# A change to a kernel

A Trainium2 kernel in raw Bass. Each change is traced through the code before it is run; then its result is given, and at the end why.

## The inputs

From the reference program:

~~~python
kernel_name = 'mk_flamingo_gated_d1_seqx_r4_20d72e'
~~~

The reference program's inputs, by name, type and shape:

~~~text
x: float32 [8, 512, 256]
ctx_1024: float32 [8, 64, 256]
mask_Bx1xSxS2_if1: int32 [8, 1, 512, 64]
g_xattn: float32 [1]
g_ffn: float32 [1]
L0_xattn_Wq: float32 [256, 256]
L0_xattn_bq: float32 [256]
L0_xattn_Wo: float32 [256, 256]
L0_xattn_bo: float32 [256]
L0_ffn_kernel: bfloat16 [256, 256]
L0_ffn_input_scale: float32 [1]
L0_ffn_kernel_scale: float32 [1]
L0_ffn_bias: bfloat16 [256]
~~~

## The kernel

This version passes the check below. Parts that the changes do not touch are left out, as marked.

~~~python
from contextlib import ExitStack
import numpy as np
import concourse.bass as bass
from concourse import mybir
ALU = mybir.AluOpType
ACT = mybir.ActivationFunctionType
AX_X = mybir.AxisListType.X
F32 = mybir.dt.float32
F32R = mybir.dt.float32r
BF16 = mybir.dt.bfloat16
FP8 = mybir.dt.float8e4
I32 = mybir.dt.int32
P = 128
MASKED = -(2.0 ** 100)
EPS = 1e-5
FP8_MAX = 240.0
# ... lines 17 to 20 left out
    ident = np.eye(P, dtype=np.float32)
    own_head = (row[:, None] // DK == np.arange(P // DK)[None, :]).astype(np.float32)
    own_half = ((np.arange(D)[None, :] // DK) % 2 == row[:, None] // KEYS).astype(np.float32)
    den = np.zeros((P, 2, 2, 2, 8), np.float32)
# ... lines 25 to 37 left out
def build(nc, x, mask, mask_t, ctx_t, ctx_v, wq_t, bq_col, bq_row, wo_t, bo_row, gates, w_ffn, s_in, s_k, bias_row,
          const_f32, const_b16, out):
    B, S, D = x.shape
    KEYS = mask.shape[2]
    H = 16
    DK = D // H
    TILES = S // P
    HALVES = D // P
    HPH = P // DK
    GROUPS = 4
    SHIFT_ROWS = KEYS + 2 * H
    PAIR = 2 * DK
    STACK = 3 * PAIR
    PAIRS_PER_HALF = P // PAIR
    BO_ROWS = 96
    STAGED = 16 * 3 * PAIRS_PER_HALF
    assert (S, D, KEYS, DK, HALVES) == (512, 256, 64, 16, 2) and B % 2 == 0
    with ExitStack() as ctx:
        def sb(name, shape, dt=F32):
            return ctx.enter_context(nc.sbuf_tensor(name, shape, dt))
        def sem(name):
            return ctx.enter_context(nc.semaphore(name))
        cf = sb("cf", [P, P + HPH + D + 64 + 2])
        ident = cf[:, 0:P]
# ... lines 62 to 65 left out
        cb = sb("cb", [P, P + 8 * P + P], BF16)
        ident_b = cb[:, 0:P]
        shift_w = cb[:, P:9 * P].rearrange("p (g c) -> p g c", g=8)
        ones_b = cb[:, 9 * P:10 * P]
        wq = sb("wq", [P, HALVES, D])
        wq_hi = sb("wq_hi", [P, HALVES, D], F32R)
        wq_lo = sb("wq_lo", [P, HALVES, D], F32R)
        wo = sb("wo", [P, HALVES, D])
        wo_hi = sb("wo_hi", [P, HALVES, D], F32R)
        wo_lo = sb("wo_lo", [P, HALVES, D], F32R)
        bq = sb("bq", [P, HALVES])
        bq_line = sb("bq_line", [1, D])
        ones_line = sb("ones_line", [1, P])
        bo_rest = sb("bo_rest", [BO_ROWS, D])
        bo_part = [sb(f"bo_part{n}", [BO_ROWS, D], BF16) for n in range(2)]
        bo_rows = sb("bo_rows", [BO_ROWS, D], BF16)
# ... lines 82 to 88 stand in the diff
        wf_q = sb("wf_q", [P, HALVES, D], BF16)
        bias_b = sb("bias_b", [P, D], BF16)
        ctxT = sb("ctxT", [P, HALVES, B * KEYS])
        kT = sb("kT", [P, HALVES, B * KEYS])
        kT_hi = sb("kT_hi", [P, HALVES, B * KEYS], F32R)
        kT_lo = sb("kT_lo", [P, HALVES, B * KEYS], F32R)
        k_stack = sb("k_stack", [STACK, HALVES, PAIRS_PER_HALF, B * KEYS], F32R)
        minus_half = sb("minus_half", [P, TILES])
        x_all = sb("x_all", [P, B, TILES, D])
        mask_i = [sb(f"mask_i{p}", [P, TILES, KEYS], I32) for p in range(2)]
        mask_ti = [sb(f"mask_ti{p}", [KEYS, S], I32) for p in range(2)]
        ctx2 = [sb(f"ctx2{p}", [P, HALVES, P]) for p in range(2)]
        stats = sb("stats", [P, TILES, 6])
        mv = sb("mv", [P, TILES, 2])
        vare = sb("vare", [P, TILES])
        rstd = sb("rstd", [P, TILES])
# ... lines 105 to 120 left out
        pv = [sb(f"pv{p}", [P, HALVES, S]) for p in range(2)]
        den = sb("den", [P, S])
        rden = sb("rden", [P, TILES * H])
        rden_x = sb("rden_x", [P, TILES, HALVES, P])
        att = sb("att", [P, HALVES, S])
        att_hi = sb("att_hi", [P, HALVES, S], F32R)
        att_lo = sb("att_lo", [P, HALVES, S], F32R)
        wf_f, wf_c = (att[:, m].rearrange("p (k d) -> p k d", k=HALVES) for m in range(2))
        wf_e = pv[1][:, 0].rearrange("p (k d) -> p k d", k=HALVES)
        stats2 = sb("stats2", [P, TILES, 6])
        mv2 = sb("mv2", [P, TILES, 2])
        vare2 = sb("vare2", [P, TILES])
        rstd2 = sb("rstd2", [P, TILES])
        u = sb("u", [P, TILES, D], BF16)
        u8 = sb("u8", [P, HALVES, S], FP8)
        y = sb("y", [P, TILES, D], BF16)
        yb = sb("yb", [P, TILES, D], BF16)
        score = [ctx.enter_context(nc.psum_tensor(f"score{s}", [P, 2 * S], F32)) for s in range(2)]
        pv_ps = ctx.enter_context(nc.psum_tensor("pv_ps", [P, S], F32))
        den_ps = ctx.enter_context(nc.psum_tensor("den_ps", [P, S], F32))
        front_ps = ctx.enter_context(nc.psum_tensor("front_ps", [P, S], F32))
# ... lines 142 to 147 stand in the diff
        x_rest_loaded = sem("x_rest_loaded")
        m_loaded = [sem(f"m_loaded{p}") for p in range(2)]
        wqhi_ready = sem("wqhi_ready")
        wqlo_ready = sem("wqlo_ready")
        wohi_ready = sem("wohi_ready")
        wolo_ready = sem("wolo_ready")
        tanh_ready = sem("tanh_ready")
# ... lines 155 to 157 left out
        scales_ready = sem("scales_ready")
        wfq_ready = sem("wfq_ready")
        wf_step = sem("wf_step")
        kt_done = sem("kt_done")
        kt_ready = sem("kt_ready")
        kthi_ready = sem("kthi_ready")
        ktlo_ready = sem("ktlo_ready")
        k_staged = sem("k_staged")
# ... lines 166 to 191 left out
        shift_ready = sem("shift_ready")
        b_done = sem("b_done")
        exp_done = sem("exp_done")
        pv_done = sem("pv_done")
        pv_copied = sem("pv_copied")
        den_copied = sem("den_copied")
        dent_done = sem("dent_done")
        rden_ready = sem("rden_ready")
        rdenx_ready = sem("rdenx_ready")
        rdent_done = sem("rdent_done")
        att_ready = sem("att_ready")
        atthi_ready = sem("atthi_ready")
        attlo_ready = sem("attlo_ready")
        wo_done = sem("wo_done")
        x1_ready = sem("x1_ready")
        stats2_done = sem("stats2_done")
        mv2_done = sem("mv2_done")
        vare2_done = sem("vare2_done")
        rstd2_done = sem("rstd2_done")
        u_ready = sem("u_ready")
        ut_done = sem("ut_done")
        u8_ready = sem("u8_ready")
        y_done = sem("y_done")
        y_ready = sem("y_ready")
# ... lines 216 to 222 stand in the diff
                eng.wait_ge(s, n)
        def wait_all(eng, first, *rest):
            rest = [(s, n) for s, n in rest if not (isinstance(n, int) and n <= 0)]
            for _, n in rest:
                if not isinstance(n, int):
# ... lines 228 to 231 left out
        def all_iterations(eng, iteration):
            def plain(i):
                iteration(i, i % 2, ahead=i + 2 < B, front=0 <= i + 1 < B, current=0 <= i < B, rear=0 <= i - 1 < B,
                          tail=i - 2 >= 0)
            for i in range(-2, 2):
                plain(i)
# ... lines 238 to 244 stand in the diff
        block = ctx.enter_context(nc.Block())
        @block.sync
        def _(sp):
            def batch_loads(b, p):
# ... lines 249 to 256 stand in the diff
            def stack_q(f):
                wait(sp, b_done, 4 * f)
                wait(sp, qhi_ready, 2 * f + 2)
                wait(sp, qlo_ready, 2 * f + 2)
                stack(q_stack, (q_hi, q_lo, q_hi), q_staged)
            def next_loads(b, k, p):
                wait_all(sp, (c_loaded, 16 * C_LOADS), (m_loaded[p], 48 * k), (mb_ready, b - 1), (mt_ready, b - 1),
# ... lines 264 to 288 stand in the diff
                if load:
                    next_loads(i + 3, half + 1, h)
            iteration(-1, 0, 0, load=True)
            iteration(0, 0, 1, load=True)
            with sp.Fori(0, (B - 4) // 2) as k:
                for h in range(2):
# ... lines 295 to 300 stand in the diff
            pool.memset(ones_line[:], 1.0)
            pool.memset(bo_rows[:], 0.0).then_inc(half_ready, 1)
            pool.wait_ge(half_ready, 1)
            def mask_bias(f, p):
                wait_all(pool, (half_ready, 1), (m_loaded[p], masks_of(f, p)),
                         (a_done, 4 * f))
                pool.tensor_scalar(mbias[:], mask_i[p][:], 0.0, MASKED, ALU.is_equal, ALU.mult).then_inc(mb_ready, 1)
            def mask_bias_by_key(e, p):
                wait_all(pool, (half_ready, 1), (m_loaded[p], masks_of(e, p)),
                         (b_done, 4 * e - 4))
                pool.tensor_scalar(shift[p][0:KEYS, :], mask_ti[p][:], 0.0, MASKED, ALU.is_equal,
                                   ALU.mult).then_inc(mt_ready, 1)
            def inverse_deviation(b, agg, first, result, first_done, result_done, agg_done, free):
                wait_all(pool, (half_ready, 1), (agg_done, b + 1),
                         (free, b))
                pool.tensor_scalar(first[:], agg[:, :, 1], EPS, None, ALU.add).then_inc(first_done, 1)
                wait(pool, first_done, b + 1)
                pool.tensor_tensor(result[:], first[:], minus_half[:], ALU.pow).then_inc(result_done, 1)
            def block_keys(f):
# ... lines 320 to 327 left out
                ins.then_inc(khi_ready, 1)
            def q_low(f, m):
                wait(pool, qhi_ready, 2 * f + m + 1)
                wait(pool, q_staged, STAGED * f)
                pool.tensor_tensor(q_lo[:, m], qf[:, m], q_hi[:, m].bitcast(F32), ALU.subtract).then_inc(qlo_ready, 1)
            def att_low(r, m):
                wait(pool, atthi_ready, 2 * r + m + 1)
                pool.tensor_tensor(att_lo[:, m], att[:, m], att_hi[:, m].bitcast(F32), ALU.subtract).then_inc(attlo_ready, 1)
            def split_bo():
                pool.wait_ge(w_loaded, 16 * W_LOADS)
                for n in range(2):
                    pool.tensor_copy(bo_part[n][:], bo_rest[:]).then_inc(bo_step, 1)
                    pool.wait_ge(bo_step, 2 * n + 1)
                    pool.tensor_tensor(bo_rest[:], bo_rest[:], bo_part[n][:], ALU.subtract).then_inc(bo_step, 1)
                    pool.wait_ge(bo_step, 2 * n + 2)
                for n, part in enumerate((bo_part[0], bo_part[1], bo_rest)):
# ... lines 344 to 350 stand in the diff
                    inverse_deviation(t, mv2, vare2, rstd2, vare2_done, rstd2_done, mv2_done, u_ready)
# ... lines 352 to 357 stand in the diff
                    q_low(f, 0)
                    q_low(f, 1)
                if ahead:
                    mask_bias_by_key(e, pc)
# ... lines 362 to 376 stand in the diff
                wait(act, zt_done, 2 * f + m + 1)
                wait(act, q_done, 2 * f)
                nc.scalar.activation(z_hi[:, m], front_ps[:, :], ACT.Copy).then_inc(zhi_ready, 1)
            def q_high(f, m):
# ... lines 381 to 383 left out
                nc.scalar.activation(q_hi[:, m], qf[:, m], ACT.Copy).then_inc(qhi_ready, 1)
            def exp(c, g):
                wait(act, b_done, 4 * c + g + 1)
                wait(act, pv_done, 4 * c + g - 3)
                nc.scalar.activation(probs[:, 2 * g:2 * g + 2], score[g % 2][:, :].rearrange("p (a s) -> p a s", a=2),
                                     ACT.Exp, scale=float(DK) ** -0.5).then_inc(exp_done, 1)
            def key_pairs(f, p):
                if isinstance(f, int) and f == 0:
                    act.wait_ge(k_staged, STAGED)
# ... lines 393 to 399 left out
            def den_copy(c):
                wait(act, pv_done, 4 * c + 4)
                wait(act, dent_done, c)
                nc.scalar.activation(den[:], den_ps[:, :], ACT.Copy).then_inc(den_copied, 1)
            def spread_reciprocals(r):
                wait(act, rden_ready, r + 1)
                nc.scalar.activation(rden_x[:].rearrange("p t m (h e) -> p (t m h) e", e=DK),
                                     rden[:].unsqueeze(2).broadcast_to((P, TILES * H, DK)),
                                     ACT.Copy).then_inc(rdenx_ready, 1)
            def u_quantise(t):
                wait_all(act, (scales_ready, 1), (ut_done, t + 1))
                nc.scalar.activation(u8[:], rear_b.rearrange("p (m s) -> p m s", m=HALVES), ACT.Copy,
                                     scale=sc[:, 3:4], saturate=False).then_inc(u8_ready, 1)
            def shift_copy(f, p):
                wait(act, nmt_done, f + 1)
                wait(act, b_done, 4 * f - 4)
                nc.scalar.activation(shift[p][KEYS:SHIFT_ROWS, :], front_b[KEYS:SHIFT_ROWS, 0:S],
                                     ACT.Copy).then_inc(shift_ready, 1)
            def pv_copy(c, p, m):
                wait(act, pv_done, 4 * c + 2 * m + 2)
                wait(act, att_ready, 2 * c - 2)
                nc.scalar.activation(pv[p][:, m], pv_ps[:, :], ACT.Copy).then_inc(pv_copied, 1)
# ... lines 422 to 439 stand in the diff
                    exp(c, 0)
                    exp(c, 1)
                if front:
                    z_high(f, 1)
                if rear:
                    spread_reciprocals(r)
                if current:
                    exp(c, 2)
                if tail:
                    u_quantise(t)
# ... lines 450 to 453 left out
                if tail:
                    y_scale(t, 0)
# ... lines 456 to 459 left out
                if tail:
                    y_scale(t, 1)
                if front:
                    key_pairs(f, pf)
# ... lines 464 to 466 left out
                if rear:
                    att_high(r, 0)
                    att_high(r, 1)
                if front:
# ... lines 471 to 480 stand in the diff
                dve.wait_ge(wqhi_ready, 1)
                nc.vector.tensor_tensor(wq_lo[:], wq[:], wq_hi[:].bitcast(F32), ALU.subtract).then_inc(wqlo_ready, 1)
                for m in range(HALVES):
                    dve.wait_ge(kt_done, m + 1)
                    nc.vector.tensor_scalar(kT[:, m], score[0][:, m * S:(m + 1) * S], bq[:, m:m + 1], None,
                                            ALU.add).then_inc(kt_ready, 1)
# ... lines 487 to 523 stand in the diff
                    ins = nc.vector.bn_stats(st[:, n], x_all[:, bass.ds(b, 1), n].rearrange("p a d -> p (a d)"))
                ins.then_inc(first_done, 1)
                wait_all(dve, (x_loaded[0], 16), (first_done, b + 1))
                for n in range(TILES):
                    ins = nc.vector.bn_aggr(agg[:, n], st[:, n])
                ins.then_inc(second_done, 1)
            def first_stats(e):
                if isinstance(e, int) and e < 2:
                    dve.wait_ge(x_loaded[e], 16)
                else:
                    dve.wait_ge(x_rest_loaded, 16)
                layer_norm_stats(e, stats, mv, stats_done, mv_done)
            def first_norm(e):
                wait(dve, rstd_done, e + 1)
                wait(dve, zt_done, 2 * e)
                for n in range(TILES):
                    ins = nc.vector.tensor_scalar(z[:, n], x_all[:, bass.ds(e, 1), n].rearrange("p a d -> p (a d)"),
                                                  mv[:, n, 0:1], rstd[:, n:n + 1], ALU.subtract, ALU.mult)
                ins.then_inc(z_ready, 1)
# ... lines 543 to 551 left out
            def q_float(f, m):
# ... lines 553 to 555 left out
                nc.vector.scalar_tensor_tensor(qf[:, m], front_ps[:, :], bq[:, m:m + 1], flag[:], ALU.add,
                                               ALU.mult).then_inc(qf_ready, 1)
            def block_values(f, p):
                wait(dve, v_done, f + 1)
                wait(dve, pv_done, 4 * f - 4)
                nc.vector.tensor_tensor(v_blk[p][:], front_ps[:, 0:D], own_half, ALU.mult).then_inc(vblk_ready, 1)
            def row_max(f, n):
                wait(dve, a_done, 4 * f + n + 1)
                nc.vector.tensor_reduce(negmax[:, n], score[n % 2][:, :].rearrange("p (h j) -> p h j", h=H), AX_X,
                                        ALU.max, negate=True).then_inc(max_done, 1)
            def split_max(f):
                wait(dve, max_done, 4 * f + 4)
                wait(dve, nmt_done, f)
                nc.vector.tensor_copy(negmax_b[:, :, 0], negmax[:]).then_inc(nmhi_ready, 1)
# ... lines 570 to 590 stand in the diff
                for n in range(TILES):
                    ins = nc.vector.tensor_scalar(u[:, n], x_all[:, bass.ds(t, 1), n].rearrange("p a d -> p (a d)"),
                                                  mv2[:, n, 0:1], rstd2[:, n:n + 1], ALU.subtract, ALU.mult)
                ins.then_inc(u_ready, 1)
            def add_bias(t, h):
                wait(dve, y_ready, 2 * t + h + 1)
                nc.vector.tensor_tensor(yb[:, 2 * h:2 * h + 2], y[:, 2 * h:2 * h + 2],
                                        bias_b[:].unsqueeze(1).broadcast_to((P, 2, D)), ALU.add).then_inc(yb_ready, 1)
            def output(t, h):
                wait(dve, yb_ready, 2 * t + h + 1)
                xb = x_all[:, bass.ds(t, 1), 2 * h:2 * h + 2].rearrange("p a t d -> p (a t d)")
                nc.vector.scalar_tensor_tensor(xb, yb[:, 2 * h:2 * h + 2].rearrange("p t d -> p (t d)"), tgate[:, 1:2],
                                               xb, ALU.mult, ALU.add).then_inc(out_ready, 1)
# ... lines 604 to 632 stand in the diff
                if front:
                    block_values(f, pf)
                if tail:
# ... lines 636 to 643 stand in the diff
                if ahead:
                    unmasked_flag(e)
# ... lines 646 to 677 stand in the diff
                    wait(pe, shift_ready, f)
                else:
                    wait(pe, zlo_ready, 2 * f + 1)
                for t in range(TILES):
                    ins = nc.tensor.transpose(front_ps[:, t * P:(t + 1) * P], z[:, t, m * P:(m + 1) * P], ident)
                ins.then_inc(zt_done, 1)
            def q_project(f, m):
# ... lines 685 to 687 left out
                if isinstance(f, int) and f == 0 and m == 0:
                    pe.wait_ge(wqlo_ready, 1)
                steps = [(a, b, k) for k in range(HALVES) for a, b in ((wq_hi, z_hi), (wq_lo, z_hi), (wq_hi, z_lo))]
                for n, (a, b, k) in enumerate(steps):
                    ins = mm(front_ps[:, :], a[:, k, m * P:(m + 1) * P], b[:, k], start=(n == 0),
                             stop=(n == len(steps) - 1))
                ins.then_inc(q_done, 1)
# ... lines 695 to 744 left out
            def weigh_values(c, p, g):
# ... lines 746 to 756 left out
                for n in range(2):
# ... lines 758 to 760 left out
                    ins = mm(den_ps[32 * jd:32 * jd + 32, :], den_w[:, m], probs[:, pair], start=(m == 0), stop=(m == 1))
                ins.then_inc(pv_done, 1)
            def den_transpose(r):
                wait(pe, den_copied, r + 1)
                wait(pe, x1_ready, 2 * r)
                for t in range(TILES):
                    ins = nc.tensor.transpose(rear_ps[:, t * P:(t + 1) * P], den[:, t * P:(t + 1) * P], ident)
                ins.then_inc(dent_done, 1)
            def rden_transpose(r, m):
                wait(pe, rdenx_ready, r + 1)
                if m == 0:
                    wait(pe, y_ready, 2 * r)
                if m == 1:
                    wait(pe, att_ready, 2 * r + 1)
# ... lines 775 to 789 stand in the diff
                        mm(dst, a[:, m, t * P:(t + 1) * P], w[:, m], start=(n == 0), stop=False)
                    ins = mm(dst, ones_b[0:BO_ROWS], bo_rows[:], start=False, stop=True)
                ins.then_inc(wo_done, 1)
            def u_transpose(r, rear):
                wait(pe, u_ready, r + 1)
                if rear:
                    wait(pe, rden_ready, r + 2)
                else:
                    wait(pe, x1_ready, 2 * r + 2)
                for m in range(HALVES):
                    for t in range(TILES):
                        ins = nc.tensor.transpose(rear_b[:, m * S + t * P:m * S + (t + 1) * P],
                                                  u[:, t, m * P:(m + 1) * P], ident_b)
                ins.then_inc(ut_done, 1)
            def ffn(r, h):
                if h == 0:
                    wait_all(pe, (wfq_ready, 1), (u8_ready, r + 1))
                else:
                    wait_all(pe, (wfq_ready, 1), (y_ready, 2 * r + 1))
                for t in (2 * h, 2 * h + 1):
                    for m in range(HALVES):
                        ins = mm(rear_ps[:, (t % 2) * D:(t % 2 + 1) * D], u8[:, m, t * P:(t + 1) * P], wf_q[:, m],
                                 start=(m == 0), stop=(m == HALVES - 1))
                ins.then_inc(y_done, 1)
            def iteration(i, pc, ahead, front, current, rear, tail):
# ... lines 815 to 853 left out
                if front:
                    scores_by_query(f, pf, 0)
                    scores_by_query(f, pf, 1)
                if ahead:
                    count_masked(e, pc)
                if front:
                    scores_by_query(f, pf, 2)
                if rear:
                    out_project(r, 0)
                if front:
                    scores_by_query(f, pf, 3)
                if rear:
                    out_project(r, 1)
# ... lines 867 to 872 stand in the diff
    import numpy as _np
    import concourse.bacc as _bacc
    from concourse import mybir as _mybir
# ... lines 876 to 911 left out
~~~

## The check

Each version is built for the chip and then run in the instruction-level simulator with its race detector on. The run must end, and the outputs must be finite and agree with the reference within bounds. A version can fail by a data race, a semaphore race, a deadlock, NaN or inf, wrong values, a read of memory that it has not written, or a refusal by the build. The simulator fills memory that was never written with NaN and refuses most reads of bytes that still belong to an earlier tile.

## Change 1, to the kernel above

~~~diff
--- before.py
+++ after.py
@@ -82,7 +82,7 @@
         gate = sb("gate", [P, 2])
         tgate = sb("tgate", [P, 2])
         scale_in = sb("scale_in", [P, 2])
-        sc = sb("sc", [P, 8])
+        sc = sb("sc", [P, 9])
         wf = sb("wf", [P, HALVES, D], BF16)
         wf_8 = sb("wf_8", [P, HALVES, D], FP8)
         wf_8h = sb("wf_8h", [P, HALVES, D], FP8)
@@ -142,6 +142,10 @@
         rear_ps = ctx.enter_context(nc.psum_tensor("rear_ps", [P, S], F32))
         front_b = front_ps[:, :].bitcast(BF16)
         rear_b = rear_ps[:, :].bitcast(BF16)
+        last_den, last_rden, last_wo = front_ps[:, :], (score[0][:, 0:S], score[0][:, S:2 * S]), (score[1][:, 0:S], score[1][:, S:2 * S])
+        last_u, last_y = pv_ps[:, :].bitcast(BF16), (den_ps[:, :], front_ps[:, :])
+        wq_loaded = sem("wq_loaded")
+        ctx_loaded = sem("ctx_loaded")
         c_loaded = sem("c_loaded")
         w_loaded = sem("w_loaded")
         x_loaded = [sem(f"x_loaded{b}") for b in range(2)]
@@ -216,7 +220,7 @@
         yb_ready = sem("yb_ready")
         out_ready = sem("out_ready")
         stored = sem("stored")
-        C_LOADS = 6
+        C_LOADS = 4
         W_LOADS = 7
         def wait(eng, s, n):
             if not (isinstance(n, int) and n <= 0):
@@ -238,7 +242,7 @@
             with eng.Fori(0, (B - 4) // 2) as k:
                 for h in range(2):
                     iteration(2 * k + (2 + h), h, ahead=True, front=True, current=True, rear=True, tail=True)
-            for i in range(B - 2, B + 2):
+            for i in range(B - 2, B):
                 plain(i)
         def masks_of(b, p):
             return 48 * ((b - p) // 2 + 1) if isinstance(b, int) else 24 * (b - p) + 48
@@ -249,8 +253,10 @@
                 sp.dma_start(mask_i[p][:], mask[b].rearrange("a (t p) j -> p (a t) j", p=P)).then_inc(m_loaded[p], 16)
                 sp.dma_start(mask_ti[p][:], mask_t[b].rearrange("a j s -> j (a s)")).then_inc(m_loaded[p], 16)
                 sp.dma_start(ctx2[p][:], ctx_v[b].rearrange("a (k p) n -> p (a k) n", p=P)).then_inc(m_loaded[p], 16)
-            def stack(dst, parts, staged):
+            def stack(dst, parts, staged, ready=(None, None, None)):
                 for n, part in enumerate(parts):
+                    if ready[n] is not None:
+                        sp.wait_ge(ready[n], 1)
                     for j in range(PAIRS_PER_HALF):
                         sp.dma_start(dst[PAIR * n:PAIR * (n + 1), :, j].bitcast(F32),
                                      part[PAIR * j:PAIR * (j + 1)].bitcast(F32)).then_inc(staged, 16)
@@ -264,25 +270,23 @@
                          (v_done, b - 1))
                 batch_loads(bass.ds(b, 1), p)
             sp.dma_start(x_all[:, 0], x[0].rearrange("(t p) d -> p t d", p=P)).then_inc(x_loaded[0], 16)
-            sp.dma_start(wq[:], wq_t.rearrange("(k p) n -> p k n", p=P)).then_inc(c_loaded, 16)
-            sp.dma_start(ctxT[:], ctx_t.rearrange("(k p) n -> p k n", p=P)).then_inc(c_loaded, 16)
+            sp.dma_start(wq[:], wq_t.rearrange("(k p) n -> p k n", p=P)).then_inc(wq_loaded, 16)
+            sp.dma_start(ctxT[:], ctx_t.rearrange("(k p) n -> p k n", p=P)).then_inc(ctx_loaded, 16)
+            sp.dma_start(cf[:], const_f32).then_inc(c_loaded, 16)
+            sp.dma_start(bq[:], bq_col).then_inc(c_loaded, 16)
+            sp.dma_start(cb[:], const_b16).then_inc(c_loaded, 16)
+            sp.dma_start(bq_line[:], bq_row).then_inc(c_loaded, 16)
             batch_loads(bass.ds(0, 1), 0)
-            sp.dma_start(cf[:], const_f32).then_inc(c_loaded, 16)
-            sp.dma_start(cb[:], const_b16).then_inc(c_loaded, 16)
-            sp.dma_start(bq[:], bq_col).then_inc(c_loaded, 16)
-            sp.dma_start(bq_line[:], bq_row).then_inc(c_loaded, 16)
             sp.dma_start(gate[:], gates.broadcast_to((P, 2))).then_inc(w_loaded, 16)
             sp.dma_start(bo_rest[:], bo_row.broadcast_to((BO_ROWS, D))).then_inc(w_loaded, 16)
             sp.dma_start(wo[:], wo_t.rearrange("(k p) n -> p k n", p=P)).then_inc(w_loaded, 16)
+            sp.dma_start(x_all[:, 1], x[1].rearrange("(t p) d -> p t d", p=P)).then_inc(x_loaded[1], 16)
+            batch_loads(bass.ds(1, 1), 1)
             sp.dma_start(wf[:], w_ffn.rearrange("(k p) n -> p k n", p=P)).then_inc(w_loaded, 16)
             sp.dma_start(scale_in[:, 0:1], s_in.broadcast_to((P, 1))).then_inc(w_loaded, 16)
             sp.dma_start(scale_in[:, 1:2], s_k.broadcast_to((P, 1))).then_inc(w_loaded, 16)
             sp.dma_start(bias_b[:], bias_row.broadcast_to((P, D))).then_inc(w_loaded, 16)
-            sp.dma_start(x_all[:, 1], x[1].rearrange("(t p) d -> p t d", p=P)).then_inc(x_loaded[1], 16)
-            batch_loads(bass.ds(1, 1), 1)
-            sp.wait_ge(kthi_ready, 1)
-            sp.wait_ge(ktlo_ready, 1)
-            stack(k_stack, (kT_hi, kT_hi, kT_lo), k_staged)
+            stack(k_stack, (kT_hi, kT_hi, kT_lo), k_staged, (kthi_ready, None, ktlo_ready))
             sp.dma_start(x_all[:, 2:B], x[2:B].rearrange("b (t p) d -> p b t d", p=P)).then_inc(x_rest_loaded, 16)
             def iteration(i, half, h, load):
                 stack_q(i + 1)
@@ -295,6 +299,13 @@
                     iteration(2 * k + (1 + h), k + 1, h, load=True)
             for i in range(B - 3, B - 1):
                 iteration(i, None, None, load=False)
+            sp.wait_ge(out_ready, 2 * B - 2)
+            sp.dma_start(out[B - 2].rearrange("(t p) d -> p t d", p=P), x_all[:, B - 2]).then_inc(stored, 16)
+            for h in range(2):
+                sp.wait_ge(out_ready, 2 * B - 1 + h)
+                sp.dma_start(out[B - 1, 2 * h * P:2 * (h + 1) * P].rearrange("(t p) d -> p t d", p=P),
+                             x_all[:, B - 1, 2 * h:2 * h + 2]).then_inc(stored, 16)
+            sp.wait_ge(stored, 16 * (B + 1))
         @block.gpsimd
         def _(pool):
             pool.memset(minus_half[:], -0.5)
@@ -344,7 +355,10 @@
                     pool.tensor_copy(bo_rows[32 * n:32 * n + 1], part[32 * n:32 * n + 1]).then_inc(bo_ready, 1)
                     pool.wait_ge(bo_ready, n + 1)
             def iteration(i, pc, ahead, front, current, rear, tail):
+                is_first = isinstance(i, int) and i == -2
                 is_second = isinstance(i, int) and i == -1
+                is_third = isinstance(i, int) and i == 0
+                later = ahead and not (isinstance(i, int) and i == -2)
                 f, r, e, t = i + 1, i - 1, i + 2, i - 2
                 pf = 1 - pc
                 if tail:
@@ -352,6 +366,8 @@
                 if front:
                     block_keys(f)
                     mask_bias(f, pf)
+                if is_second:
+                    split_bo()
                 if ahead:
                     inverse_deviation(e, mv, vare, rstd, vare_done, rstd_done, mv_done, z_ready)
                 if front:
@@ -362,15 +378,19 @@
                 if rear:
                     att_low(r, 0)
                     att_low(r, 1)
-                if is_second:
-                    split_bo()
             all_iterations(pool, iteration)
+            inverse_deviation(B - 2, mv2, vare2, rstd2, vare2_done, rstd2_done, mv2_done, u_ready)
+            for h in range(2):
+                half = slice(2 * h, 2 * h + 2)
+                pool.wait_ge(mv2_done, B + h)
+                pool.wait_ge(u_ready, B - 1)
+                pool.tensor_scalar(vare2[:, half], mv2[:, half, 1], EPS, None, ALU.add).then_inc(vare2_done, 1)
+                pool.wait_ge(vare2_done, B + h)
+                pool.tensor_tensor(rstd2[:, half], vare2[:, half], minus_half[:, half], ALU.pow).then_inc(rstd2_done, 1)
         @block.scalar
         def _(act):
-            act.wait_ge(c_loaded, 16 * C_LOADS)
+            act.wait_ge(wq_loaded, 16)
             nc.scalar.activation(wq_hi[:], wq[:], ACT.Copy).then_inc(wqhi_ready, 1)
-            act.wait_ge(w_loaded, 16 * W_LOADS)
-            nc.scalar.activation(tgate[:], gate[:], ACT.Tanh).then_inc(tanh_ready, 1)
             act.wait_ge(kt_ready, 2)
             nc.scalar.activation(kT_hi[:], kT[:], ACT.Copy).then_inc(kthi_ready, 1)
             def z_high(f, m):
@@ -422,18 +442,25 @@
             def att_high(r, m):
                 wait(act, att_ready, 2 * r + m + 1)
                 nc.scalar.activation(att_hi[:, m], att[:, m], ACT.Copy).then_inc(atthi_ready, 1)
+            def store(t):
+                wait(act, out_ready, 2 * t + 2)
+                act.dma_start(out[bass.ds(t, 1)].rearrange("a (n p) d -> p a n d", p=P),
+                              x_all[:, bass.ds(t, 1)]).then_inc(stored, 16)
             def y_scale(t, h):
                 wait(act, y_done, 2 * t + h + 1)
                 nc.scalar.activation(y[:, 2 * h:2 * h + 2], rear_ps[:, :].rearrange("p (a d) -> p a d", a=2), ACT.Copy,
                                      scale=sc[:, 4:5]).then_inc(y_ready, 1)
-            def store(t):
-                wait(act, out_ready, 2 * t + 2)
-                act.dma_start(out[bass.ds(t, 1)].rearrange("a (n p) d -> p a n d", p=P),
-                              x_all[:, bass.ds(t, 1)]).then_inc(stored, 16)
             def iteration(i, pc, ahead, front, current, rear, tail):
+                is_first = isinstance(i, int) and i == -2
                 is_second = isinstance(i, int) and i == -1
+                is_third = isinstance(i, int) and i == 0
+                later = ahead and not (isinstance(i, int) and i == -2)
                 c, f, r, t = i, i + 1, i - 1, i - 2
                 pf = 1 - pc
+                if is_second:
+                    act.wait_ge(w_loaded, 16 * W_LOADS)
+                    nc.scalar.activation(tgate[:], gate[:], ACT.Tanh).then_inc(tanh_ready, 1)
+                    nc.scalar.activation(wo_hi[:], wo[:], ACT.Copy).then_inc(wohi_ready, 1)
                 if front:
                     z_high(f, 0)
                 if current:
@@ -471,10 +498,21 @@
                     shift_copy(f, pf)
                 if tail:
                     store(t)
-                if is_second:
-                    nc.scalar.activation(wo_hi[:], wo[:], ACT.Copy).then_inc(wohi_ready, 1)
             all_iterations(act, iteration)
-            act.wait_ge(stored, 16 * B)
+            spread_reciprocals(B - 1)
+            u_quantise(B - 2)
+            att_high(B - 1, 0)
+            y_scale(B - 2, 0)
+            att_high(B - 1, 1)
+            y_scale(B - 2, 1)
+            for h in range(2):
+                act.wait_ge(ut_done, B + h)
+                nc.scalar.activation(u8[:, :, 2 * h * P:2 * (h + 1) * P],
+                                     last_u.rearrange("p (m s) -> p m s", m=HALVES)[:, :, 2 * h * P:2 * (h + 1) * P],
+                                     ACT.Copy, scale=sc[:, 3:4], saturate=False).then_inc(u8_ready, 1)
+                act.wait_ge(y_done, 2 * B - 1 + h)
+                nc.scalar.activation(y[:, 2 * h:2 * h + 2], last_y[h].rearrange("p (a d) -> p a d", a=2), ACT.Copy,
+                                     scale=sc[:, 4:5]).then_inc(y_ready, 1)
         @block.vector
         def _(dve):
             def split_projection():
@@ -487,37 +525,37 @@
             def split_keys():
                 dve.wait_ge(kthi_ready, 1)
                 nc.vector.tensor_tensor(kT_lo[:], kT[:], kT_hi[:].bitcast(F32), ALU.subtract).then_inc(ktlo_ready, 1)
-            def prepare_rear():
+            def prepare_scales():
                 dve.wait_ge(tanh_ready, 1)
                 dve.wait_ge(wohi_ready, 1)
                 nc.vector.tensor_tensor(wo_lo[:], wo[:], wo_hi[:].bitcast(F32), ALU.subtract).then_inc(wolo_ready, 1)
                 nc.vector.reciprocal(sc[:, 0:2], scale_in[:]).then_inc(wf_step, 1)
                 dve.wait_ge(wf_step, 1)
                 nc.vector.tensor_scalar(sc[:, 5:6], sc[:, 0:1], sc[:, 0:1], None, ALU.mult).then_inc(wf_step, 1)
-                nc.vector.tensor_scalar(wf_f, wf[:], sc[:, 1:2], None, ALU.mult).then_inc(wf_step, 1)
+                nc.vector.tensor_scalar(sc[:, 8:9], scale_in[:, 0:1], scale_in[:, 1:2], None, ALU.mult)
                 dve.wait_ge(wf_step, 2)
                 nc.vector.tensor_scalar(sc[:, 2:3], sc[:, 5:6], FP8_MAX ** 2 / D, None, ALU.is_gt).then_inc(wf_step, 1)
+                dve.wait_ge(wf_step, 3)
+                nc.vector.tensor_scalar(sc[:, 6:7], sc[:, 2:3], -0.5, 1.0, ALU.mult, ALU.add)
+                nc.vector.tensor_scalar(sc[:, 7:8], sc[:, 2:3], 1.0, None, ALU.add).then_inc(wf_step, 1)
                 dve.wait_ge(wf_step, 4)
+                nc.vector.tensor_scalar(sc[:, 3:4], sc[:, 0:1], sc[:, 6:7], None, ALU.mult)
+                nc.vector.tensor_scalar(sc[:, 4:5], sc[:, 8:9], sc[:, 7:8], None, ALU.mult).then_inc(scales_ready, 1)
+            def prepare_ffn():
+                nc.vector.tensor_scalar(wf_f, wf[:], sc[:, 1:2], None, ALU.mult).then_inc(wf_step, 1)
+                dve.wait_ge(wf_step, 5)
                 nc.vector.tensor_scalar(wf_c, wf_f, FP8_MAX, -FP8_MAX, ALU.min, ALU.max)
-                nc.vector.tensor_scalar(sc[:, 6:7], sc[:, 2:3], -0.5, 1.0, ALU.mult, ALU.add)
-                nc.vector.tensor_scalar(sc[:, 7:8], sc[:, 2:3], 1.0, None, ALU.add)
-                nc.vector.tensor_scalar(sc[:, 5:6], scale_in[:, 0:1], scale_in[:, 1:2], None,
-                                        ALU.mult).then_inc(wf_step, 1)
-                dve.wait_ge(wf_step, 5)
-                nc.vector.tensor_scalar(sc[:, 3:4], sc[:, 0:1], sc[:, 6:7], None, ALU.mult)
-                nc.vector.tensor_scalar(sc[:, 4:5], sc[:, 5:6], sc[:, 7:8], None, ALU.mult).then_inc(scales_ready, 1)
-                nc.vector.tensor_copy(wf_8[:], wf_c, saturate=False)
                 nc.vector.tensor_scalar(wf_8h[:], wf_f, 0.5, None, ALU.mult, saturate=False).then_inc(wf_step, 1)
                 dve.wait_ge(wf_step, 6)
-                nc.vector.tensor_scalar(wf_f, wf_8h[:], 2.0, None, ALU.mult)
-                nc.vector.tensor_scalar(wf_c, wf_8h[:], FP8_MAX / 2, -FP8_MAX / 2, ALU.min,
-                                        ALU.max).then_inc(wf_step, 1)
+                nc.vector.tensor_copy(wf_8[:], wf_c, saturate=False)
+                nc.vector.tensor_scalar(wf_f, wf_8h[:], 2.0, None, ALU.mult).then_inc(wf_step, 1)
                 dve.wait_ge(wf_step, 7)
-                nc.vector.scalar_tensor_tensor(wf_e.rearrange("p a b -> p (a b)"),
-                                               wf_c.rearrange("p a b -> p (a b)"), -2.0,
-                                               wf_f.rearrange("p a b -> p (a b)"), ALU.mult,
+                nc.vector.tensor_scalar(wf_c, wf_8h[:], FP8_MAX / 2, -FP8_MAX / 2, ALU.min, ALU.max).then_inc(wf_step, 1)
+                dve.wait_ge(wf_step, 8)
+                nc.vector.scalar_tensor_tensor(wf_e.rearrange("p a b -> p (a b)"), wf_c.rearrange("p a b -> p (a b)"),
+                                               -2.0, wf_f.rearrange("p a b -> p (a b)"), ALU.mult,
                                                ALU.add).then_inc(wf_step, 1)
-                dve.wait_ge(wf_step, 8)
+                dve.wait_ge(wf_step, 9)
                 nc.vector.tensor_tensor(wf_q[:], wf_8[:], wf_e, ALU.add).then_inc(wfq_ready, 1)
             def layer_norm_stats(b, st, agg, first_done, second_done):
                 for n in range(TILES):
@@ -570,21 +608,21 @@
                 wait(dve, nmhi_ready, f + 1)
                 nc.vector.tensor_tensor(negmax_b[:, :, 1], negmax[:], negmax_b[:, :, 0],
                                         ALU.subtract).then_inc(nm_ready, 1)
-            def reciprocals(r):
+            def reciprocals(r, ps):
                 wait(dve, dent_done, r + 1)
-                src = rear_ps[:, :].rearrange("p (t a b m h e) -> p t a b m h e", t=TILES, a=2, b=2, m=2, h=2)
+                src = ps.rearrange("p (t a b m h e) -> p t a b m h e", t=TILES, a=2, b=2, m=2, h=2)
                 dst = rden[:].rearrange("p (t m a b h) -> p t m a b h", t=TILES, m=2, a=2, b=2)
                 for a in range(2):
                     for m in range(HALVES):
                         ins = nc.vector.reciprocal(dst[:, :, m, a], src[:, :, 1 - a, :, m, :, 0])
                 ins.then_inc(rden_ready, 1)
-            def attend(r, p, m):
+            def attend(r, p, m, ps):
                 wait(dve, rdent_done, 2 * r + m + 1)
-                nc.vector.tensor_tensor(att[:, m], rear_ps[:, :], pv[p][:, m], ALU.mult).then_inc(att_ready, 1)
-            def residual(r, h):
+                nc.vector.tensor_tensor(att[:, m], ps, pv[p][:, m], ALU.mult).then_inc(att_ready, 1)
+            def residual(r, h, ps):
                 wait(dve, wo_done, 2 * r + h + 1)
                 xb = x_all[:, bass.ds(r, 1), 2 * h:2 * h + 2].rearrange("p a t d -> p (a t d)")
-                nc.vector.scalar_tensor_tensor(xb, rear_ps[:, :], tgate[:, 0:1], xb, ALU.mult,
+                nc.vector.scalar_tensor_tensor(xb, ps, tgate[:, 0:1], xb, ALU.mult,
                                                ALU.add).then_inc(x1_ready, 1)
             def second_norm(t):
                 wait(dve, rstd2_done, t + 1)
@@ -604,29 +642,37 @@
             def iteration(i, pc, ahead, front, current, rear, tail):
                 is_first = isinstance(i, int) and i == -2
                 is_second = isinstance(i, int) and i == -1
+                is_third = isinstance(i, int) and i == 0
+                later = ahead and not (isinstance(i, int) and i == -2)
                 f, r, e, t = i + 1, i - 1, i + 2, i - 2
                 pf = 1 - pc
+                if is_first:
+                    first_stats(e)
+                    dve.wait_ge(wq_loaded, 16)
+                    first_norm(e)
+                    dve.wait_ge(c_loaded, 16 * C_LOADS)
+                    split_projection()
+                    split_keys()
                 if front:
                     z_low(f, 0)
                 if rear:
-                    reciprocals(r)
+                    reciprocals(r, rear_ps[:, :])
                 if tail:
                     second_norm(t)
                 if front:
                     z_low(f, 1)
-                if is_first:
-                    dve.wait_ge(c_loaded, 16 * C_LOADS)
-                    split_projection()
+                if is_second:
+                    prepare_scales()
+                if is_third:
+                    prepare_ffn()
                 if front:
                     q_float(f, 0)
-                if ahead:
+                if later:
                     first_stats(e)
                 if front:
                     q_float(f, 1)
-                if ahead:
+                if later:
                     first_norm(e)
-                if is_first:
-                    split_keys()
                 if tail:
                     add_bias(t, 0)
                     output(t, 0)
@@ -636,8 +682,8 @@
                     add_bias(t, 1)
                     output(t, 1)
                 if rear:
-                    attend(r, pf, 0)
-                    attend(r, pf, 1)
+                    attend(r, pf, 0, rear_ps[:, :])
+                    attend(r, pf, 1, rear_ps[:, :])
                 if front:
                     row_max(f, 0)
                     row_max(f, 1)
@@ -646,32 +692,67 @@
                 if front:
                     row_max(f, 2)
                 if rear:
-                    residual(r, 0)
+                    residual(r, 0, rear_ps[:, :])
                 if front:
                     row_max(f, 3)
                     split_max(f)
                 if rear:
-                    residual(r, 1)
+                    residual(r, 1, rear_ps[:, :])
                     wait_all(dve, (x_loaded[0], 16), (x1_ready, 2 * r + 2))
                     layer_norm_stats(r, stats2, mv2, stats2_done, mv2_done)
-                if is_second:
-                    prepare_rear()
             all_iterations(dve, iteration)
+            r = B - 1
+            reciprocals(r, last_den)
+            second_norm(B - 2)
+            for m in range(HALVES):
+                attend(r, r % 2, m, last_rden[m])
+            for m in range(HALVES):
+                dve.wait_ge(atthi_ready, 2 * r + m + 1)
+                nc.vector.tensor_tensor(att_lo[:, m], att[:, m], att_hi[:, m].bitcast(F32),
+                                        ALU.subtract).then_inc(attlo_ready, 1)
+            add_bias(B - 2, 0)
+            add_bias(B - 2, 1)
+            output(B - 2, 0)
+            output(B - 2, 1)
+            for h in range(2):
+                residual(r, h, last_wo[h])
+                dve.wait_ge(x1_ready, 2 * r + h + 1)
+                for n in (2 * h, 2 * h + 1):
+                    ins = nc.vector.bn_stats(stats2[:, n], x_all[:, r, n])
+                ins.then_inc(stats2_done, 1)
+                dve.wait_ge(stats2_done, B + h)
+                for n in (2 * h, 2 * h + 1):
+                    ins = nc.vector.bn_aggr(mv2[:, n], stats2[:, n])
+                ins.then_inc(mv2_done, 1)
+            for h in range(2):
+                dve.wait_ge(rstd2_done, B + h)
+                for n in (2 * h, 2 * h + 1):
+                    ins = nc.vector.tensor_scalar(u[:, n], x_all[:, r, n], mv2[:, n, 0:1], rstd2[:, n:n + 1],
+                                                  ALU.subtract, ALU.mult)
+                ins.then_inc(u_ready, 1)
+            for h in range(2):
+                add_bias(r, h)
+                output(r, h)
         @block.tensor
         def _(pe):
             mm = nc.tensor.matmul
-            pe.wait_ge(c_loaded, 16 * C_LOADS)
+            pe.wait_ge(wq_loaded, 16)
+            pe.wait_ge(ctx_loaded, 16)
             for m in range(HALVES):
                 for k in range(HALVES):
                     ins = mm(score[0][:, m * S:(m + 1) * S], wq[:, k, m * P:(m + 1) * P], ctxT[:, k], start=(k == 0),
                              stop=(k == HALVES - 1))
                 ins.then_inc(kt_done, 1)
             def count_masked(e, p):
+                if isinstance(e, int) and e == 0:
+                    pe.wait_ge(c_loaded, 16 * C_LOADS)
                 wait(pe, mt_ready, e + 1)
                 wait(pe, vblk_ready, e)
                 mm(front_ps[:, :], ones_b[0:KEYS], shift[p][0:KEYS], start=True, stop=True).then_inc(masked_counted, 1)
             def z_transpose(f, m):
                 wait(pe, z_ready, f + 1)
+                if isinstance(f, int) and f == 0 and m == 0:
+                    pe.wait_ge(c_loaded, 16 * C_LOADS)
                 if m == 0 and isinstance(f, int) and f == 0:
                     wait(pe, flag_ready, 1)
                 elif m == 0:
@@ -775,15 +856,15 @@
                 for t in range(TILES):
                     ins = nc.tensor.transpose(rear_ps[:, t * P:(t + 1) * P], rden_x[:, t, m], ident)
                 ins.then_inc(rdent_done, 1)
-            def out_project(r, h):
+            def out_project(r, h, banks=None):
                 wait(pe, attlo_ready, 2 * r + 2)
                 if isinstance(r, int) and r == 0 and h == 0:
                     pe.wait_ge(wolo_ready, 1)
                     pe.wait_ge(bo_ready, 3)
-                if h == 1:
+                if h == 1 and not banks:
                     wait(pe, x1_ready, 2 * r + 1)
                 for t in (2 * h, 2 * h + 1):
-                    dst = rear_ps[:, (t % 2) * D:(t % 2 + 1) * D]
+                    dst = (banks[h] if banks else rear_ps[:, :])[:, (t % 2) * D:(t % 2 + 1) * D]
                     steps = [(a, w, m) for m in range(HALVES)
                              for a, w in ((att_hi, wo_hi), (att_lo, wo_hi), (att_hi, wo_lo))]
                     for n, (a, w, m) in enumerate(steps):
@@ -867,6 +948,40 @@
                 if front:
                     negmax_transpose(f, ahead)
             all_iterations(pe, iteration)
+            r = B - 1
+            pe.wait_ge(den_copied, B)
+            pe.wait_ge(shift_ready, B)
+            for t in range(TILES):
+                ins = nc.tensor.transpose(last_den[:, t * P:(t + 1) * P], den[:, t * P:(t + 1) * P], ident)
+            ins.then_inc(dent_done, 1)
+            u_transpose(B - 2, False)
+            pe.wait_ge(rdenx_ready, B)
+            pe.wait_ge(exp_done, 4 * B - 1)
+            for m in range(HALVES):
+                for t in range(TILES):
+                    ins = nc.tensor.transpose(last_rden[m][:, t * P:(t + 1) * P], rden_x[:, t, m], ident)
+                ins.then_inc(rdent_done, 1)
+            ffn(B - 2, 0)
+            pe.wait_ge(exp_done, 4 * B)
+            out_project(r, 0, last_wo)
+            ffn(B - 2, 1)
+            out_project(r, 1, last_wo)
+            pe.wait_ge(pv_copied, 2 * B)
+            for h in range(2):
+                pe.wait_ge(u_ready, B + h)
+                for m in range(HALVES):
+                    for t in (2 * h, 2 * h + 1):
+                        ins = nc.tensor.transpose(last_u[:, m * S + t * P:m * S + (t + 1) * P],
+                                                  u[:, t, m * P:(m + 1) * P], ident_b)
+                ins.then_inc(ut_done, 1)
+            for h in range(2):
+                pe.wait_ge(u8_ready, B + h)
+                pe.wait_ge(rden_ready, B)
+                for t in (2 * h, 2 * h + 1):
+                    for m in range(HALVES):
+                        ins = mm(last_y[h][:, (t % 2) * D:(t % 2 + 1) * D], u8[:, m, t * P:(t + 1) * P], wf_q[:, m],
+                                 start=(m == 0), stop=(m == HALVES - 1))
+                ins.then_inc(y_done, 1)
 _INS = ["x", "mask", "mask_t", "ctx_t", "ctx_v", "wq_t", "bq_col", "bq_row", "wo_t", "bo_row", "gates", "w_ffn", "s_in",
         "s_k", "bias_row", "const_f32", "const_b16"]
 def kernel(**inputs):
~~~

### Trace

1. The diff in order.
- `sc` grows from 8 to 9 columns. Aliases appear: `last_den` (front_ps), `last_rden` (two banks of score[0]), `last_wo` (two banks of score[1]), `last_u` (pv_ps as BF16), `last_y` (den_ps, front_ps). New semaphores are `wq_loaded` and `ctx_loaded`, and `C_LOADS` is 4.
- `all_iterations` stops at i = B-1.
- SP: loads are reordered, `stack` gets per-part waits, and final stores are added.
- Pool: `split_bo` moves earlier, and the last inverse deviations are written out, those of B-1 by halves.
- Act: the initial waits change, tanh and `wo_hi` move to the start of i = -1, and there is a written-out tail.
- DVE: `prepare_rear` splits into `prepare_scales` (i=-1) and `prepare_ffn` (i=0), i=-2 is reordered, and there is a tail with `att_lo` on DVE.
- PE: new initial waits, `banks` in `out_project`, and a tail.

2. Load counts. `c_loaded` now gets cf, bq, cb, bq_line: 4 x 16 = 64 = 16*C_LOADS. `w_loaded` still gets seven. Act reads `wq` after `wq_loaded`, and PE reads `wq` and `ctxT` after both new waits. DVE waits for all of `c_loaded` before `split_projection` reads `bq`. PE waits for it before `ones_b` in `count_masked(0)` and before `ident` in `z_transpose(0,0)`. The left-out body of `block_keys` cannot be judged. The visible reads are covered.

3. Can startup lock? SP issues every c and w load before its first `wait_ge(kthi_ready)`. DVE at i=-2 does stats(0), then `first_norm(0)` on Pool's `rstd_done`, then projection and keys. PE's `kt_done` needs none of that, and `ktlo_ready` then releases SP. Act at i=-1 issues tanh and `wo_hi` first, so `prepare_scales` is fed. No cycle.

4. `wf_step`. Reciprocal 1, sc5 2, sc2 3, sc7 4. Then `wf_f` 5, `wf_8h` 6, second `wf_f` 7, `wf_c` 8, `wf_e` 9. Each wait precedes the dependent read. The unsignalled sc8, sc6, first `wf_c` and `wf_8` each precede a signalled op on the strict FIFO DVE whose count is waited for. sc column 8 fits in 9 columns.

5. Does moving `prepare_ffn` to i=0 expose `wf_e` = pv[1][:,0]? Act writes pv[1] at c=1 after `pv_done` 6, which needs probabilities from q of batch 1. `q_float(1,0)` follows `prepare_ffn` on the DVE. The att aliases are first overwritten by `attend(0)`, on DVE at i=1. Both are ordered.

6. Tail semaphores, with `attlo_ready` incremented by two engines. Pool stops at 2B-2, and DVE adds 2B-1 and 2B. DVE's `residual(B-2,1)` waited `wo_done` 2B-2, for which PE had waited `attlo_ready` 2B-2, so the increments are ordered and the old `att_lo` readers are finished. `mv2_done`, `stats2_done`, `vare2_done` and `rstd2_done` each reach B-1 by whole batches, then B and B+1; the waits use B+h. `u8_ready` does the same. `y_done` ends at 2B-2 for batch B-2, then 2B-1 and 2B. Stores: Act B-2, SP 3, total B+1, matching `16 * (B + 1)`.

7. Tail deadlock. PE transposes den, then u(B-2), which needs `second_norm` on DVE, placed after `reciprocals`. Act spreads, and PE writes both `last_rden` banks. `ffn(B-2,0)` feeds `y_scale(B-2,0)`, and Act reaches `att_high(B-1,1)`. DVE `att_lo` reaches 2B, `out_project(r,0)` runs, then `ffn(B-2,1)` on `y_ready` 2B-3. Later PE transposes both u halves before either last matmul half, while Act needs only `ut_done` B for its first part. No cycle.

8. PSUM reuse at the tail. front_ps waits `shift_ready` B. score[0] waits `exp_done` 4B-1, and score[1] waits 4B. pv_ps waits `pv_copied` 2B. den_ps was freed by `den_copied` B, and front_ps again by `rden_ready` B. Each previous tenant has finished.

9. Now two halves within one new tenant. `last_wo[0]` and `last_wo[1]` are distinct 2 KiB banks, as are the `last_rden` and `last_y` pairs, so DVE or Act may read one while PE writes the other. `last_u` differs: pv_ps is [128, 512] F32, 2 KiB, one bank. As BF16 it is 1024 columns; h=0 takes 0:256 and 512:768, h=1 takes 256:512 and 768:1024. The columns are disjoint but the bank and all quadrants are shared.

10. What orders Act's read of half 0 against PE's write of half 1? Act: `act.wait_ge(ut_done, B + h)`, then an activation from `last_u...[:, :, 0:256]`. PE, after incrementing `ut_done` to B, waits only `pe.wait_ge(u_ready, B + h)` with h=1, then transposes into pv_ps. `u_ready` B+1 comes from DVE's second pair of `tensor_scalar` ops, which wait only `rstd2_done` B+1. That comes from Pool and from stats taken before. None depends on `u8_ready` B. PE's first wait on `u8_ready` B stands after both transpose groups.

11. Can they overlap in time? DVE needs two 256-column ops for the second half of u, while Act streams 512 elements per partition, about 186 + 427 ns by the Trainium skill's ScalarE page. PE's four transposes of half 1 become ready inside or near that window. The skill's PSUM page says that TensorE writing and ScalarE reading one bank and quadrant together raises `PSUM_COLLISION` even on disjoint columns; the guard must be per bank.

12. In `ffn` and `out_project` on rear_ps, halves are separated by `y_ready` and `x1_ready`. The new transpose halves have no counterpart: no wait on `u8_ready` B before h=1.

13. Weighing: load counts, scale chain, semaphore totals and tail queue order close. What remains open is Act's read of pv_ps half 0 against PE's write of half 1, in one bank with no ordering. No value error or deadlock precedes it, so the forecast is a data race of the PSUM bank kind. The remaining doubt is whether disjoint columns in one bank are flagged.

Verdict before the run: it fails with a data race (chance of passing: 24 in 100).

### Result

The version failed with a data race.

~~~text
PsumBankConflict: PSUM bank conflict (core 0): PE WRITE(pv_ps) and the earlier Activation READ(pv_ps) both use PSUM bank 4, partitions 0-31, and nothing orders them: the earlier instruction is Activation instruction #168 and engine PE is only synchronized with Activation instructions through #167.
Prior Instruction I-1005 : ACT Activation wait:S[ut_done]>=8 out=[dt.float8e4@u8_set:[[1024, 128], [512, 2], [1, 256]]] in=[dt.bfloat16@pv_ps_set:[[1024, 128], [512, 2], [1, 256]], 0, dt.float32@sc_set+3:[[9, 128], [1, 1]], 0] func=ActivationFunctionType.Copy  update:S[u8_ready]++1
Current Instruction I-3068 :  PE Matmult wait:S[u_ready]>=9 out=[dt.bfloat16@pv_ps_set+256:[[1024, 128], [1, 128]]] in=[dt.bfloat16@cb_set:[[1280, 128], [1, 128]], dt.bfloat16@u_set+512:[[1024, 128], [1, 128]]] start_tensor_calc=True stop_tensor_calc=True is_transpose=True tile_size=(128, 128) tile_position=(0, 0) 
~~~

## Trying a fix

Steps 9 to 12 found this. With B = 8, Activation #168 waits `ut_done` 8 and PE waits `u_ready` 9: bank 4 is half 0's read against half 1's transpose. PE must wait `u8_ready` B first; moving half 1 to another bank would change more lines.

~~~diff
--- before.py
+++ after.py
@@ -970,4 +970,5 @@
             for h in range(2):
                 pe.wait_ge(u_ready, B + h)
+                pe.wait_ge(u8_ready, B - 1 + h)
                 for m in range(HALVES):
                     for t in (2 * h, 2 * h + 1):
~~~

For h=0 the new count B-1 was already needed by `ffn(B-2, 0)`. For h=1 it is raised by Act's first half, which needs only `ut_done` B, so no cycle arises: Act then waits `y_done` 2B-1, which PE reaches after both transpose groups. No total changes. The later `last_y` halves use different banks. The remaining risk is a second fault, hidden behind this one or resting on lines left out. Chance of passing: 88 in 100.

The patched version passed the check.

The run confirms the added order; the patched version was not run on a chip. The wait on `u8_ready` cures the fault and gives up the overlap of PE's second transposes with Act's first quantisation. The halves, their banks and the written-out tail stay. The forecast's "needs only `ut_done` B" is too narrow: in Act's queue that activation also follows `y_scale(B - 2, 1)`, which waits for `y_done` 2B-2.

## Why change 1 failed

The deciding rule is the Trainium skill's PSUM page: any two engines on one bank and quadrant must be ordered, disjoint columns included. Before the change `u_transpose` wrote both halves, raised `ut_done` once, and Act read them in one activation, so no second write could meet the read. On a chip, by that page, an overlap raises `PSUM_COLLISION` and can corrupt the read; not run.

The trace in hindsight. The forecast was right. Steps 9, 10 and 12 decided it, and the message names exactly that pair.

Step 11 is false in "about 186 + 427 ns". The 186 ns is for immediate scale and bias, but this activation has `scale=sc[:, 3:4]`, a pointer operand that adds about 93 ns, so the figure is about 279 + 427 = 706 ns. The window is longer, and the finding stands.

The result settles the doubt of step 13: disjoint columns in one bank are flagged. Step 2 left the body of `block_keys` unjudged; the patched version passed without a change there.

To carry over. When a change splits a PSUM hand-off into halves so that one engine reads the first while PE writes the second, check that the halves lie in different banks or in different 32-partition quadrants, or that the second write is ordered after the read, for example by PE's wait for the reader's semaphore.
